# A change to a kernel

A Trainium2 kernel in raw Bass. Each change is traced through the code before it is run; then its result is given, and at the end why.

## The kernel

This version passes the check below. Parts that the changes do not touch are left out, as marked.

~~~python
import concourse.bass as bass
from concourse import mybir
from contextlib import ExitStack
import numpy as np
class Counter:
    def __init__(self, handle, unit=1):
        self.handle, self.unit, self.value = handle, unit, 0
    def give(self):
        self.value += self.unit
        return self, self.value
class Queue:
    def __init__(self, counter):
        self.steps, self.counter = [], counter
    def do(self, make, *marks, counter=None, quiet=False):
        mark = None if quiet else (counter or self.counter).give()
        self.steps.append((make, marks, mark))
        return mark
    def emit(self, engine):
        reached = {}
        for make, marks, mark in self.steps:
# ... lines 21 to 27 left out
def recurrent_gated_moe(nc: bass.Bass, x, w13t, w2t, router_wt, router_b, gate_wt, gate_b_row, state_wt, input_wt,
                        state_b, input_b, rec_at, out_wt, out_b_row, ln_w, ln_b, out, x_parts_dram, y_dram, ys_dram):
# ... lines 30 to 32 left out
    P = 128
    T, D = x.shape
    KD = D // P
    NT = T // P
    E = router_wt.shape[2]
    N = rec_at.shape[0]
    F = w2t.shape[0]
    TOPK = 4
    ROUTE_SCALE = 2.5
    EPS = 1e-5
    BT = 4
    NB = NT // BT
    BW = BT * P
    G = P // N
    L = 16
    C = BW // L
    SEQS = 2
    XS, WS = 16.0, 64.0
    DESCALE = 1.0 / (XS * WS)
    NBLK = T * TOPK // P + E
    NPAIR = NBLK // 2
    WG, W2 = KD * 2 * F, D
    WE = 2 * WG + 2 * W2
    STAGES = 4
    SPLIT3 = ((0, 0), (0, 1), (1, 0))
    ctx = ExitStack()
    with ctx:
        def sb(name, shape, dt=f32):
            return ctx.enter_context(nc.sbuf_tensor(name, shape, dt))
        def sem(name, unit=1):
            return Counter(ctx.enter_context(nc.semaphore(name)), unit)
# ... lines 64 to 66 left out
        w_shared = sb("w_shared", [P, WE], f16)
        w_stage = sb("w_stage", [P, STAGES, WG + W2])
        xT = sb("xT", [P, 2, KD, T], f16)
        xn_f = sb("xn_f", [P, BT, D])
        xn_parts = sb("xn_parts", [P, 2, BT, 2, D], f16)
        zn_f = sb("zn_f", [P, BT, D])
        zn_parts = sb("zn_parts", [P, BT, 2, D], f16)
        zT = sb("zT", [P, 2, KD, BW], f16)
# ... lines 75 to 87 left out
        lnw_sb = sb("lnw_sb", [P, KD])
        lnb_sb = sb("lnb_sb", [P, KD])
        router_f = sb("router_f", [P, KD, E])
        router_p = sb("router_p", [P, 2, KD, E], f16)
        router_bias = sb("router_bias", [P, E])
        gate_p = sb("gate_p", [P, 2, KD, D], f16)
        state_pad = sb("state_pad", [P, 2, KD, 2 * P - N], f16)
# ... lines 95 to 99 left out
        H = [sb(f"H{i}", [P, C, L]) for i in range(2)]
# ... lines 101 to 110 left out
        h_parts = sb("h_parts", [P, 2, 2, 2, F], f16)
# ... lines 112 to 126 left out
        chosen_before = scratch_of((NB + 1) * E // 2, "p (b e) -> p b e", dt=f16, e=E)
# ... lines 128 to 159 left out
        def stage_of(width, pattern=None, **dims):
            v = stages[:, used[0]:used[0] + width]
            used[0] += width
            assert used[0] <= STAGES * (WG + W2)
            return v.rearrange(pattern, **dims) if pattern else v
        gate_f = stage_of(KD * D, "p (k d) -> p k d", k=KD)
        state_f = stage_of(2 * KD * N, "p (i k n) -> p i k n", i=2, k=KD)
        state_rep = stage_of(KD * G * N, "p (k g n) -> p k g n", k=KD, g=G)
        state_sum = stage_of(KD * N, "p (k n) -> p k n", k=KD)
        state_w = stage_of(KD * N, "p (k n) -> p k n", k=KD)
# ... lines 170 to 172 left out
        sh_silu = xn_parts[:, 0, 0:2, :, :].rearrange("p b i d -> p (b i d)").bitcast(f32)
        sh_h = xn_parts[:, 0, 2:4, :, :].rearrange("p b i d -> p (b i d)").bitcast(f32)
        sh_parts = xn_parts[:, 1, 0:2, :, :].rearrange("p b i d -> p b (i d)")
        sh_y = xn_f[:, :, :].rearrange("p (s b) d -> p s b d", s=2)
# ... lines 177 to 182 left out
        XG_RING, YS_RING = 6, 4
        xT_flat = xT[:, :, :, :].rearrange("p i k t -> p (i k t)")
# ... lines 185 to 190 left out
        FIN_RING = 8
        fin_ring = w_all[:, :, :].rearrange("p e w -> p (e w)")[:, 0:FIN_RING * 2 * (TOPK + 1) * D].bitcast(f32)\
            .rearrange("p (r k d) -> p r k d", r=FIN_RING, k=TOPK + 1)
        bank = [ctx.enter_context(nc.psum_tensor(f"bank{i}", [P, 512], f32)) for i in range(8)]
        s_pe, s_act, s_dve, s_pool = sem("pe_done"), sem("act_done"), sem("dve_done"), sem("pool_done")
        pe, act, dve, pool, sync = Queue(s_pe), Queue(s_act), Queue(s_dve), Queue(s_pool), Queue(None)
        def load(dst, src, name, *marks, queue=None):
            return (queue or sync).do(lambda e: e.dma_start(dst, src), *marks, counter=sem(name, 16))
# ... lines 199 to 221 left out
        for j, cmp in enumerate((ALU.is_ge, ALU.is_gt)):
# ... lines 223 to 236 left out
        s_bd = sem("rec_in", 16)
        for g in range(G):
            rec_in = sync.do(lambda e, g=g: e.dma_start(rec_bd[g * N:(g + 1) * N, g * N:(g + 1) * N], rec_at), z[3],
                             counter=s_bd)
        r_hi = dve.do(lambda e: e.tensor_scalar(router_p[:, 0, :, :], router_f[:, :, :], WS, None, ALU.mult), router_in)
        r_lo = dve.do(lambda e: e.scalar_tensor_tensor(out=router_p[:, 1, :, :], in0=router_f[:, :, :], scalar=WS,
                                                       in1=router_p[:, 0, :, :], op0=ALU.mult, op1=ALU.subtract), r_hi)
        stage_free, w_ready, staged = [()] * STAGES, {}, {}
        s_w13 = [sem(f"w13_in{i}", 16) for i in range(STAGES)]
        s_w2 = [sem(f"w2_in{i}", 16) for i in range(STAGES)]
        ORDER_E = (E, *range(E))
        def load_weights(n):
            e_idx, i = ORDER_E[n], n % STAGES
            staged[n] = (
                sync.do(lambda q: q.dma_start(stage[i][:, 0:WG], w13t[:, e_idx, :]), *stage_free[i], counter=s_w13[i]),
                sync.do(lambda q: q.dma_start(stage[i][:, WG:WG + W2], w2t[:, e_idx, :]), *stage_free[i], counter=s_w2[i]))
        def split_weights(n):
            e_idx, st = ORDER_E[n], stage[n % STAGES]
            dst = w_shared[:, :] if e_idx == E else w_all[:, e_idx, :]
            marks = []
            for hi, lo, src in ((dst[:, 0:WG], dst[:, WG:2 * WG], st[:, 0:WG]),
                                (dst[:, 2 * WG:2 * WG + W2], dst[:, 2 * WG + W2:WE], st[:, WG:WG + W2])):
                w = act.do(lambda q, src=src: q.activation(src, src, ACT.Copy, scale=WS), *staged[n])
                h = act.do(lambda q, hi=hi, src=src: q.activation(hi, src, ACT.Copy), w)
                marks.append(pool.do(lambda q, hi=hi, lo=lo, src=src: q.tensor_tensor(lo, src, hi, ALU.subtract), h))
            stage_free[n % STAGES], w_ready[e_idx] = (marks[1],), (h, marks[1])
            if n + STAGES <= E:
# ... lines 264 to 270 stand in the diff
            for n in range(q * SB, (q + 1) * SB):
                st = dve.do(lambda e, n=n: e.bn_stats(stats[:, n, :], x_sb[:, n, :]), x_in[n // XL])
            for n in range(q * SB, (q + 1) * SB):
                mv = dve.do(lambda e, n=n: e.bn_aggr(mean_var[:, n, :], stats[:, n, :]), st)
            v = mean_var[:, r, 1]
            a = dve.do(lambda e: e.tensor_scalar(var2[:, 0, r], v, 1.0, EPS, ALU.mult, ALU.add), mv)
            b = dve.do(lambda e: e.tensor_scalar(var2[:, 1, r], v, 1.0 + EPS, EPS * EPS, ALU.mult, ALU.add), mv)
            stats_of[q] = act.do(lambda e: e.activation(root2[:, :, r], var2[:, :, r], ACT.Sqrt), a, b)
        def norm_scale(q):
            r = slice(q * SB, (q + 1) * SB)
            y = dve.do(lambda e: e.reciprocal(rstd2[:, :, r], root2[:, :, r]), stats_of[q])
            y = dve.do(lambda e: e.tensor_tensor(newton[:, :, r], rstd2[:, :, r], rstd2[:, :, r], ALU.mult), y)
            y = dve.do(lambda e: e.tensor_tensor(newton[:, :, r], newton[:, :, r], var2[:, :, r], ALU.mult), y)
            y = dve.do(lambda e: e.tensor_scalar(newton[:, :, r], newton[:, :, r], -0.5 * XS, 1.5 * XS, ALU.mult, ALU.add), y)
            rstd_ready.append(dve.do(lambda e: e.tensor_tensor(rstd2[:, :, r], rstd2[:, :, r], newton[:, :, r], ALU.mult), y))
        TP = [bank[0], bank[1]]
        tp = {"n": 0, "free": [(), ()]}
        def transposed(src_of, dst, ready, engine, *extra):
            s = tp["n"] % 2
            tb = TP[s][:, :].bitcast(f16)
            for j in range(2 * BT):
                t = pe.do(lambda e, j=j: e.transpose(tb[:, j * P:(j + 1) * P], src_of(j), ident_h[:, :]),
                          idh, *ready, *tp["free"][s], quiet=j < 2 * BT - 1)
            view = tb.rearrange("p (k t) -> p k t", k=KD) if len(dst.shape) == 3 else tb
            copy = (lambda e: e.activation(dst, view, ACT.Copy)) if engine is act else (lambda e: e.tensor_copy(dst, view))
            ev = engine.do(copy, t, *extra)
            tp["free"][s], tp["n"] = (ev,), tp["n"] + 1
            return t, ev
        ROUTE = [bank[2], bank[7]]
        parts_free, xf_free, xT_ready, xp_out, xn_made = [(), ()], [(), ()], {}, [], {}
        s_xp = [sem(f"x_parts_out{i}", 16) for i in range(2)]
        xp_view = x_parts_dram.rearrange("(n p) (i d) -> p n i d", p=P, i=2)
        def x_norm(b):
            ready, s = rstd_ready[b * BT // SB], b % 2
            xf = (xn_f, zn_f)[s]
            for i in range(BT):
                nx = dve.do(lambda e, n=b * BT + i, i=i: e.tensor_scalar(xf[:, i, :], x_sb[:, n, :], mean_var[:, n, 0:1],
                                                                         rstd2[:, 0, n:n + 1], ALU.subtract, ALU.mult),
                            ready, *xf_free[s])
            xh = act.do(lambda e: e.activation(xn_parts[:, s, :, 0, :], xf[:, :, :], ACT.Copy), nx, *parts_free[s])
            xl = pool.do(lambda e: e.tensor_tensor(xn_parts[:, s, :, 1, :], xf[:, :, :], xn_parts[:, s, :, 0, :],
                                                   ALU.subtract), xh, *parts_free[s])
            xf_free[s], xn_made[b] = (xl,), (xh, xl)
            xp_out.append(sync.do(lambda e: e.dma_start(xp_view[:, b * BT:(b + 1) * BT, :, :], xn_parts[:, s, :, :, :]), xl,
                                  counter=s_xp[s]))
        def x_transpose(b):
            s, made = b % 2, []
            for part in range(2):
                t, ev = transposed(lambda j, part=part: xn_parts[:, s, j % BT, part, (j // BT) * P:(j // BT + 1) * P],
                                   xT[:, part, :, b * BW:(b + 1) * BW], (xn_made[b][part],), dve if part else act)
                made.append(ev)
            parts_free[s] = (t, xp_out[b])
            xT_ready[b] = tuple(made)
        R, RANK = {"scored": {}}, bank[3]
        def route_batch(b):
            cols = slice(b * BT * E, (b + 1) * BT * E)
            order = [(pa, pw, k) for k in range(KD) for pa in range(2) for pw in range(2)]
            for n in range(b * BT, (b + 1) * BT):
                for j, (pa, pw, k) in enumerate(order):
                    rt = pe.do(lambda e, n=n, j=j, pa=pa, pw=pw, k=k:
                               e.matmul(ROUTE[b % 2][:, n * E:(n + 1) * E], xT[:, pa, k, n * P:(n + 1) * P],
                                        router_p[:, pw, k, :], start=j == 0, stop=j == len(order) - 1),
                               *xT_ready[b], r_lo, *R["scored"].get(b - 2, ()), quiet=j < len(order) - 1)
            R["sc"] = act.do(lambda e: e.activation(scores[:, :, :].rearrange("p n e -> p (n e)")[:, cols], ROUTE[b % 2][:, cols],
                                                    ACT.Sigmoid, scale=DESCALE), rt)
# ... lines 336 to 349 left out
                iota_e[:, None, :].to_broadcast([P, BT * TOPK, E]), ALU.is_equal), m, iotas[1])
            def add(out_, a, c, *marks):
                return dve.do(lambda e: e.tensor_tensor(out_, a, c, ALU.add), *marks)
            m = add(chosen_2[:, :, :, :], chosen[:, r, 0:2, :], chosen[:, r, 2:4, :], m)
            any_ = add(chosen_any[:, r, :], chosen_2[:, :, 0, :], chosen_2[:, :, 1, :], m)
            m = add(chosen_2[:, 0:2, 0, :], chosen_any[:, first:first + 2, :], chosen_any[:, first + 2:first + 4, :], any_)
            m = add(chosen_batch if b else chosen_before[:, 1, :], chosen_2[:, 0, 0, :], chosen_2[:, 1, 0, :], m)
            if b:
                m = add(chosen_before[:, b + 1, :], chosen_before[:, b, :], chosen_batch, m)
            R["before", b + 1], R["any", b] = m, any_
        def rank_batch(b):
            first = b * BT
            out_of = RANK[:, first * E:(first + BT) * E]
            pe.do(lambda e: e.matmul(out_of, before_h[:, :], chosen_any[:, first:first + BT, :].rearrange("p n e -> p (n e)"),
                                     start=True, stop=False), R["any", b], before_ready, quiet=True)
            if b:
                pe.do(lambda e: e.matmul(out_of.rearrange("p (t e) -> p t e", e=E), ones_h[:, :],
                                         chosen_before[:, b:b + 1, :].to_broadcast([P, BT, E]), start=False, stop=False),
                      R["before", b], ones_ready[2], quiet=True)
            for i in range(BT - 1):
                R["rank"] = pe.do(lambda e, i=i: e.matmul(
# ... lines 371 to 384 stand in the diff
                route_batch(b - 2)
            if b < NB:
                split_weights(b)
            if 0 <= b - 4 < NB:
# ... lines 389 to 436 stand in the diff
                      R["before", NB])
            m = dve.do(lambda e: e.tensor_scalar(count_i[0:E, 0:1], SMALL[0:E, 0:1], float(P - 1), None, ALU.add), c)
            m = dve.do(lambda e: e.tensor_scalar(count_i[0:E, 1:2], count_i[0:E, 0:1], 7, None,
                                                 ALU.arith_shift_right), m)
            m = dve.do(lambda e: e.tensor_copy(nblk_f[0:E, :], count_i[0:E, 1:2]), m)
            nb = dve.do(lambda e: e.tensor_copy(nblk_h[0:E, :], nblk_f[0:E, 0:1].to_broadcast([E, P])), m)
            pe.do(lambda e: e.matmul(SMALL[:, 32:32 + E], nblk_h[0:E, :], tri_h[:, 1, :], start=True, stop=True), nb,
                  tri_ready, quiet=True)
            be = pe.do(lambda e: e.matmul(SMALL[0:E, 64:65], tri_h[:, 0, :], nblk_h[0:E, 0:1], start=True, stop=True))
            bs = dve.do(lambda e: e.tensor_copy(blk_start[:, :], SMALL[:, 32:32 + E]), be)
            be = dve.do(lambda e: e.tensor_copy(blk_end[0:E, :], SMALL[0:E, 64:65]), be)
            R["slot_e"] = dve.do(lambda e: e.scalar_tensor_tensor(
                out=slot_e[:, :, :], in0=blk_start[:, None, :].to_broadcast([P, NT, E]), scalar=float(P),
                in1=RANK[:, :].rearrange("p (n e) -> p n e", e=E), op0=ALU.mult, op1=ALU.add), bs, R["rank"])
            d = dve.do(lambda e: e.tensor_scalar(ended[0:E, :], iota_blk[0:E, :], blk_end[0:E, 0:1], None, ALU.is_ge), be)
            R["eb"] = pe.do(lambda e: e.matmul(SMALL[0:1, 128:128 + NBLK], ones_col[0:E, :], ended[0:E, :], start=True,
                                               stop=True), d, ones_ready[0])
        def pick(dst, src, ready):
            m = dve.do(lambda e: e.tensor_tensor(picked[:, :, :, :], chosen[:, :, :, :],
                                                 src[:, :, None, :].to_broadcast([P, NT, TOPK, E]), ALU.mult), ready)
# ... lines 457 to 466 left out
        def table_tile(n):
# ... lines 468 to 470 left out
            hi = dve.do(lambda e: e.tensor_tensor(hi_hot[:, r, :, :], iota_4[:, :, :], each(slot_hi, NBLK), ALU.is_equal),
                        R["slots"], iotas[0], *hot_free[r])
            lo = dve.do(lambda e: e.tensor_tensor(lo_hot[:, r, :, :], iota_4[:, 0:P, :], each(slot_lo, P), ALU.is_equal),
                        R["slots"], *hot_free[r])
            lo = dve.do(lambda e: e.tensor_tensor(lo_hot[:, r, :, :], lo_hot[:, r, :, :], each(entry_h, P), ALU.mult), lo,
                        entry_ready)
            for k in range(TOPK):
                m = pe.do(lambda e, k=k: e.matmul(TABLE[:, 0:NBLK], lo_hot[:, r, :, k], hi_hot[:, r, :, k],
                                                  start=n == 0 and k == 0, stop=n == NT - 1 and k == TOPK - 1),
                          hi, lo, quiet=k < TOPK - 1)
            hot_free[r] = (m,)
            R["table"] = m
        def finish_table():
            m = dve.do(lambda e: e.tensor_copy(rows_f[:, :], TABLE[:, 0:NBLK]), R["table"])
            a = dve.do(lambda e: e.scalar_tensor_tensor(out=empty[:, :], in0=rows_f[:, :], scalar=0.0, in1=pad_row[:, :],
                                                        op0=ALU.is_equal, op1=ALU.mult), m, iotas[3])
# ... lines 487 to 496 left out
        def pick_weights(i):
            q = NT // 4
            r = slice(i * q, (i + 1) * q)
            m = dve.do(lambda e: e.tensor_tensor(picked[:, r, :, :], chosen[:, r, :, :],
                                                 scores[:, r, None, :].to_broadcast([P, q, TOPK, E]), ALU.mult), R["table"])
# ... lines 502 to 504 left out
        def route_weights():
# ... lines 506 to 508 left out
            m = dve.do(lambda e: e.tensor_tensor(topk_w[:, :, :], topk_w[:, :, :],
                                                 norm[:, :, None].to_broadcast([P, NT, TOPK]), ALU.mult), m)
            R["weights"] = dve.do(lambda e: e.tensor_scalar(topk_w[:, :, :], topk_w[:, :, :], ROUTE_SCALE / WS, None,
                                                            ALU.mult), m)
        MID = P - N
        def load_small():
            free = tuple(m for marks in stage_free for m in marks)
            gate_in = load(gate_f, gate_wt, "gate_in", *free)
            state_in = load(state_f[:, 0, :, :], state_wt, "state_in", *free)
            input_in = load(state_f[:, 1, :, :], input_wt, "input_in", *free)
            gb_in = load(bias_in[:, 0, :], gate_b_row, "gb_in", *free)
            ob_in = load(bias_in[:, 1, :], out_b_row, "ob_in", *free)
            R["small"] = (gate_in, state_in, input_in, gb_in, ob_in)
        def state_weights():
# ... lines 523 to 525 left out
            srep = dve.do(lambda e: e.tensor_copy(state_rep[:, :, :, :],
                                                  state_sum[:, :, None, :].to_broadcast([P, KD, G, N])), ssum)
            for k in range(KD):
                sw = dve.do(lambda e, k=k: e.tensor_scalar(state_w[:, k, :], state_sum[:, k, :], lnw_sb[:, k:k + 1], WS,
                                                           ALU.mult, ALU.mult), ssum, lnw_in)
            hi = dve.do(lambda e: e.tensor_copy(state_pad[:, 0, :, MID:P], state_w[:, :, :]), sw, z[4])
            R["state_w"] = dve.do(lambda e: e.tensor_tensor(state_pad[:, 1, :, MID:P], state_w[:, :, :],
                                                            state_pad[:, 0, :, MID:P], ALU.subtract), hi)
            for k in range(KD):
                mm = pe.do(lambda e, k=k: e.matmul(SMALL[:, 0:1], state_rep[:, k, :, :].rearrange("p g n -> p (g n)"),
                                                   lnb_sb[:, k:k + 1], start=k == 0, stop=k == KD - 1), srep, lnb_in, R["experts"])
# ... lines 537 to 539 left out
        def bias_weights():
            gate_in, _, _, gb_in, ob_in = R["small"]
            for k in range(KD):
                mm = pe.do(lambda e, k=k: e.matmul(TABLE[0:1, 0:D], lnb_sb[:, k:k + 1], gate_f[:, k, :], start=k == 0,
                                                   stop=k == KD - 1), gate_in, lnb_in, R["tokens"], R["rows"])
            b0 = dve.do(lambda e: e.tensor_tensor(bias_f[:, 0, :], bias_in[:, 0, :], TABLE[0:1, 0:D], ALU.add), gb_in, mm)
            R["bias_0"] = b0
            b1 = dve.do(lambda e: e.tensor_scalar(bias_f[:, 0, :], bias_f[:, 0, :], 1.0 / DESCALE, None, ALU.mult), b0)
            last = dve.do(lambda e: e.tensor_scalar(bias_f[:, 1, :], bias_in[:, 1, :], 1.0 / DESCALE, None, ALU.mult),
                          ob_in)
            s_br = sem("bias_rows_in", 16)
            for j in range(3):
                part = dve.do(lambda e, j=j: e.tensor_copy(bias_part[:, j, :, :], bias_f[:, :, :]), b1, last)
                if j < 2:
                    last = dve.do(lambda e, j=j: e.tensor_tensor(bias_f[:, :, :], bias_f[:, :, :], bias_part[:, j, :, :],
                                                                 ALU.subtract), part)
                R["bias_rows"] = sync.do(lambda e, j=j: e.dma_start(bias_rows[j:j + 1, :, :], bias_part[:, j, :, :]), part,
                                         counter=s_br)
            R["gate_bias_product"] = mm
        def gate_weights():
            mm = R["gate_bias_product"]
            for k in range(KD):
                gw = dve.do(lambda e, k=k: e.tensor_scalar(gate_f[:, k, :], gate_f[:, k, :], lnw_sb[:, k:k + 1], WS,
                                                           ALU.mult, ALU.mult), mm, lnw_in)
            hi = dve.do(lambda e: e.tensor_copy(gate_p[:, 0, :, :], gate_f[:, :, :]), gw)
            R["gate_w"] = dve.do(lambda e: e.tensor_tensor(gate_p[:, 1, :, :], gate_f[:, :, :], gate_p[:, 0, :, :],
                                                           ALU.subtract), hi)
        U, GATE = bank[6], bank[7]
        Z = {"f": xf_free[1], "parts": (), "T": (), "gate": ()}
        gate_ready = {}
        def z_norm(b):
            ready = rstd_ready[b * BT // SB]
            for i in range(BT):
                Z["zn"] = dve.do(lambda e, n=b * BT + i, i=i: e.tensor_scalar(
                    zn_f[:, i, :], x_sb[:, n, :], mean_var[:, n, 0:1], rstd2[:, 1, n:n + 1], ALU.subtract, ALU.mult),
                    ready, *Z["f"])
        def z_hi(b):
            Z["hi"] = act.do(lambda e: e.activation(zn_parts[:, :, 0, :], zn_f[:, :, :], ACT.Copy), Z["zn"], *Z["parts"])
        def z_lo(b):
            lo = dve.do(lambda e: e.tensor_tensor(zn_parts[:, :, 1, :], zn_f[:, :, :], zn_parts[:, :, 0, :],
                                                  ALU.subtract), Z["hi"], *Z["parts"])
            Z["f"], Z["made"] = (lo,), (Z["hi"], lo)
        def z_transpose(b, part):
            t, ev = transposed(lambda j: zn_parts[:, j % BT, part, (j // BT) * P:(j // BT + 1) * P], zT[:, part, :, :],
                               (Z["made"][part],), act if part == 0 else dve, *Z["T"])
            Z["parts"] = (t,)
            Z.setdefault("ev", []).append(ev)
        def z_input(b):
            ready, Z["ev"] = tuple(Z["ev"][-2:]), []
            Z["ready"] = ready
            steps = [(k, pz, pw) for k in range(KD) for pz, pw in SPLIT3]
            for j, (k, pz, pw) in enumerate(steps):
                R["u"] = pe.do(lambda e, j=j, k=k, pz=pz, pw=pw:
                               e.matmul(U[:, :], state_pad[:, pw, k, MID - b * N:MID - b * N + P], zT[:, pz, k, :],
                                        start=b == 0 and j == 0, stop=b == NB - 1 and j == len(steps) - 1),
                               *ready, R["state_w"], R["state_bias"], quiet=j < len(steps) - 1)
        def z_gate(b, half):
            for i2 in range(2):
                i = half * 2 + i2
                steps = [(k, pz, pw) for k in range(KD) for pz, pw in SPLIT3]
                for j, (k, pz, pw) in enumerate(steps):
                    pe.do(lambda e, i=i, i2=i2, j=j, k=k, pz=pz, pw=pw:
                          e.matmul(GATE[:, i2 * D:(i2 + 1) * D], zT[:, pz, k, i * P:(i + 1) * P], gate_p[:, pw, k, :],
                                   start=j == 0, stop=False), R["gate_w"], R["bias_0"], *Z["ready"], *Z["gate"],
                          quiet=True)
                gm = pe.do(lambda e, i2=i2: e.matmul(GATE[:, i2 * D:(i2 + 1) * D], ones_row3[:, :], bias_rows[:, 0, :],
                                                     start=False, stop=True), R["bias_rows"], ones_ready[1])
            n = b * BT + half * 2
            gs = act.do(lambda e: e.activation(mix_sb[:, n:n + 2, :].rearrange("p n d -> p (n d)"), GATE[:, :],
                                               ACT.Tanh, scale=0.5 * DESCALE), gm, R["weights"])
            Z["gate"], Z["T"] = (gs,), (gm,)
            gate_ready[n] = gate_ready[n + 1] = gs
        def u_done():
            R["u_sb"] = act.do(lambda e: e.activation(u_sb[:, :, :].rearrange("p c j -> p (c j)"), U[:, :], ACT.Identity,
                                                      bias=state_bias[:, 0:1], scale=DESCALE), R["u"], R["state_bias"])
        SP = [bank[6], bank[7]]
        scan = {"tanh": None, "n": 0, "start": None, "free": None}
        def scan_step(p, j):
            if scan["free"] is None:
                scan["free"] = [(R["u_sb"],), Z["gate"]]
            n = scan["n"]
            sp, first = SP[n % 2], p == 0 and j == 0
            a = pe.do(lambda e: e.matmul(sp[:, 0:C], ident_f[:, :], u_sb[:, :, j], start=True, stop=first), idf,
                      R["u_sb"], *scan["free"][n % 2])
# ... lines 624 to 628 left out
            scan["tanh"], scan["n"], scan["free"][n % 2] = t, n + 1, (t,)
        def scan_shift(p):
            n = scan["n"]
            sp = SP[n % 2]
            m = pe.do(lambda e: e.matmul(sp[:, 0:1], shift_f[:, :], H[p][:, C - 1:C, L - 1], start=True, stop=True),
                      shift_ready, scan["tanh"], *scan["free"][n % 2])
            dve.do(lambda e: e.tensor_copy(start[p][:, 1:C], H[p][:, 0:C - 1, L - 1]), scan["tanh"])
            b = dve.do(lambda e: e.tensor_copy(start[p][:, 0:1], sp[:, 0:1]), m)
            scan["n"], scan["start"], scan["free"][n % 2] = n + 1, b, (b,)
        def scan_check():
# ... lines 639 to 642 left out
            m = pe.do(lambda e: e.matmul(sp[0:1, 0:1], differ_max[:, :], ones_col[:, :], start=True, stop=True), d,
                      ones_ready[0], *scan["free"][n % 2])
            R["flag"] = dve.do(lambda e: e.tensor_copy(flag[:, :], sp[0:1, 0:1]), m)
        GU, HT, YP = [bank[2], bank[3]], bank[4], bank[5]
        s_xg = [sem(f"x_gathered{i}", 16) for i in range(XG_RING)]
        s_ys = [sem(f"y_scattered{i}", 16) for i in range(YS_RING)]
        M = {"gathered": {}, "xg_read": {}, "xT": {}, "gu": {}, "gu_free": {}, "h": {}, "ht_free": (), "yp_free": (),
             "scattered": {}, "down": {}, "ys": {}, "hf": {}, "htc": {}, "hT": {}}
        expert_value = {}
        def gather(n):
            free = (M["xg_read"][n - XG_RING],) if n >= XG_RING else (shared["last"], *xp_out)
            for j in range(2):
                M["gathered"][n] = pool.do(lambda e, j=j: e.indirect_dma_start(
                    out=x_ring[:, n % XG_RING, j, :], out_offset=None, in_=x_parts_dram,
                    in_offset=bass.IndirectOffsetOnAxis(ap=token_of[:, 2 * n + j:2 * n + j + 1], axis=0)),
                    R["tokens"], *free, counter=s_xg[n % XG_RING])
        def scatter(n):
            for j in range(2):
                M["scattered"][n] = pool.do(lambda e, j=j: e.indirect_dma_start(
                    out=y_dram, out_offset=bass.IndirectOffsetOnAxis(ap=row_of[:, 2 * n + j:2 * n + j + 1], axis=0),
                    in_=y_ring[:, n % YS_RING, j, :], in_offset=None), R["rows"], M["ys"][n],
                    counter=s_ys[n % YS_RING])
        VL = 8
        def load_experts(b0):
            def make(e):
# ... lines 668 to 670 left out
                for i, v in enumerate(values):
                    expert_value[b0 + i] = v
                return loads[-1]
            pe.do(make, R["experts"], quiet=True)
        def pair_x(n):
            s = n % 2
            free = (M["gu"][n - 2],) if n >= 2 else (shared["last"],)
            t, M["xT"][n] = transposed(lambda j: x_ring[:, n % XG_RING, j // 4, (j % 4) * P:(j % 4 + 1) * P],
                                       xg_T[:, s, :], (M["gathered"][n],), dve, *free)
            M["xg_read"][n] = t
        def pair_up(n):
            gu = GU[n % 2]
            for j in range(2):
# ... lines 684 to 686 left out
                steps = [(k, px, pw) for k in range(KD) for px, pw in SPLIT3]
                for i, (k, px, pw) in enumerate(steps):
                    M["gu"][n] = pe.do(lambda e, b=b, j=j, i=i, k=k, px=px, pw=pw: e.matmul(
                        gu[:, j * 2 * F:(j + 1) * 2 * F],
                        xg_T[:, n % 2, ((j * 2 + px) * KD + k) * P:((j * 2 + px) * KD + k + 1) * P],
                        w_all[:, bass.ds(expert_value[b], 1), pw * WG + k * 2 * F:pw * WG + (k + 1) * 2 * F],
                        start=i == 0, stop=i == len(steps) - 1), M["xT"][n], *all_w,
                        *M["gu_free"].get(n - 2, gu_first), quiet=i < len(steps) - 1)
            gv = gu[:, :].rearrange("p (b f) -> p b f", b=2)
            sg = act.do(lambda e: e.activation(silu_sb[:, n % 2, :, :], gv[:, :, 0:F], ACT.Silu, scale=DESCALE),
                        M["gu"][n], *M["hf"].get(n - 2, ()))
            hf = dve.do(lambda e: e.scalar_tensor_tensor(out=h_sb[:, n % 2, :, :], in0=gv[:, :, F:2 * F], scalar=DESCALE,
                                                         in1=silu_sb[:, n % 2, :, :], op0=ALU.mult, op1=ALU.mult), sg,
                        *M["hf"].get(n - 2, ()))
            M["gu_free"][n] = (hf,)
        def pair_split(n):
            hf, = M["gu_free"][n]
            hh = act.do(lambda e: e.activation(h_parts[:, n % 2, :, 0, :], h_sb[:, n % 2, :, :], ACT.Copy), hf,
                        *M["htc"].get(n - 2, ()))
            hl = dve.do(lambda e: e.tensor_tensor(h_parts[:, n % 2, :, 1, :], h_sb[:, n % 2, :, :],
                                                  h_parts[:, n % 2, :, 0, :], ALU.subtract), hh)
            M["h"][n], M["hf"][n] = (hh, hl), (hl,)
        def pair_h(n):
            tb = HT[:, :].bitcast(f16)
            for q in range(4):
                t = pe.do(lambda e, q=q: e.transpose(tb[:, q * P:(q + 1) * P], h_parts[:, n % 2, q // 2, q % 2, :],
                                                     ident_h[:, :]), *M["h"][n], *M["ht_free"], quiet=q < 3)
            M["htc"][n] = (t,)
            c = dve.do(lambda e: e.tensor_copy(hT_sb[:, n % 2, :, :, :].rearrange("p b i f -> p (b i f)"), tb[:, 0:4 * P]),
                       t, *((M["down"][n - 2],) if n >= 2 else ()))
            M["ht_free"], M["hT"][n] = (c,), c
        def pair_down(n):
            for j in range(2):
                for i, (ph, pw) in enumerate(SPLIT3):
                    m = pe.do(lambda e, b=2 * n + j, j=j, i=i, ph=ph, pw=pw: e.matmul(
                        YP[:, j * D:(j + 1) * D], hT_sb[:, n % 2, j, ph, :],
                        w_all[:, bass.ds(expert_value[b], 1), 2 * WG + pw * W2:2 * WG + (pw + 1) * W2],
                        start=i == 0, stop=i == 2), M["hT"][n], *M["yp_free"], quiet=not (i == 2 and j == 1))
            M["down"][n] = m
            r = n % YS_RING
            free = (M["scattered"][n - YS_RING],) if n >= YS_RING else ()
            y = act.do(lambda e: e.activation(y_ring[:, r, :, :].rearrange("p b d -> p (b d)"), YP[:, :], ACT.Copy),
                       m, *free)
            M["yp_free"], M["ys"][n] = (y,), y
# ... lines 731 to 769 left out
        def general_recurrence():
            for q, steps in ((pe, fallback_pe), (act, fallback_act), (dve, fallback_dve)):
                q.do(steps, quiet=True)
        O = {"free": [(), ()]}
        Hv = [H_p[:, i, :, :].rearrange("p c j -> p (c j)") for i in range(2)]
        def out_weights():
            outw_in = sync.do(lambda e: e.dma_start(zn_f[:, 1, :], out_wt), *Z["f"], counter=sem("outw_in", 16))
            zero = pool.do(lambda e: e.memset(outw_p[:, :, :, :], 0.0), shared["last"])
            hi = dve.do(lambda e: e.tensor_scalar(outw_c[:, 0, :], zn_f[:, 1, :], WS, None, ALU.mult), outw_in)
            lo = dve.do(lambda e: e.scalar_tensor_tensor(out=outw_c[:, 1, :], in0=zn_f[:, 1, :], scalar=WS,
                                                         in1=outw_c[:, 0, :], op0=ALU.mult, op1=ALU.subtract), hi)
            s_ow = sem("outw_placed", 16)
            for g in range(G):
                O["w"] = sync.do(lambda e, g=g: e.dma_start(outw_p[g * N:(g + 1) * N, :, g, :],
                                                            outw_c[g * N:(g + 1) * N, :, :]), lo, zero, counter=s_ow)
        def state_parts():
            hh = act.do(lambda e: e.activation(H_p[:, 0, :, :], H[1][:, :, :], ACT.Copy, scale=XS), R["flag"])
            O["h"] = (hh, dve.do(lambda e: e.scalar_tensor_tensor(out=H_p[:, 1, :, :], in0=H[1][:, :, :], scalar=XS,
                                                                  in1=H_p[:, 0, :, :], op0=ALU.mult, op1=ALU.subtract), hh))
        def out_mix(n):
            ob, g, i = SP[n % 2], n // BT, n % BT
            for j, (ph, pw) in enumerate(SPLIT3):
                pe.do(lambda e, j=j, ph=ph, pw=pw, ob=ob, g=g, i=i:
                      e.matmul(ob[:, 0:D], Hv[ph][:, i * P:(i + 1) * P], outw_p[:, pw, g, :], start=j == 0, stop=False),
                      *O["h"], O["w"], *O["free"][n % 2], quiet=True)
            om = pe.do(lambda e, ob=ob: e.matmul(ob[:, 0:D], ones_row3[:, :], bias_rows[:, 1, :], start=False, stop=True),
                       R["bias_rows"])
            q = dve.do(lambda e: e.tensor_scalar(xn_f[:, n % BT, :], x_sb[:, n, :], mean_var[:, n, 0:1],
                                                 rstd2[:, 0, n:n + 1], ALU.subtract, ALU.mult),
                       *shared["y_free"][0], *shared["y_free"][1], *O.get(("q", n - BT), ()))
            a = dve.do(lambda e: e.scalar_tensor_tensor(out=mix_sb[:, n, :], in0=mix_sb[:, n, :], scalar=1.0,
                                                        in1=ob[:, 0:D], op0=ALU.add, op1=ALU.mult), om, gate_ready[n])
            O["free"][n % 2] = (a,)
            O["mix", n] = dve.do(lambda e: e.scalar_tensor_tensor(
                out=mix_sb[:, n, :], in0=mix_sb[:, n, :], scalar=0.5 * DESCALE * XS, in1=xn_f[:, n % BT, :], op0=ALU.mult,
# ... lines 805 to 828 stand in the diff
        for b in range(NB):
            side += [(1.2, z_norm, b), (0.5, z_hi, b), (1.0, z_lo, b), (1.0, z_transpose, b, 0), (1.0, z_transpose, b, 1),
                     (2.6, z_input, b), (2.8, z_gate, b, 0), (2.8, z_gate, b, 1)]
        side += [(0.5, u_done)]
        for p in range(2):
            side += [(1.0, scan_step, p, j) for j in range(L)] + [(0.5, scan_shift, p)]
        side += [(0.5, out_weights), (0.5, scan_check), (2.0, general_recurrence), (1.0, state_parts)]
        side += [(1.4, out_mix, n) for n in range(NT)]
        whole, spent = sum(step[0] for step in side), 0.0
        def beside(share):
            nonlocal spent
            while side and spent < share * whole:
                cost, step, *args = side.pop(0)
                step(*args)
                spent += cost
        AHEAD = XG_RING - 2
        for n in range(AHEAD):
            gather(n)
        pair_x(0)
        pair_x(1)
        pair_up(0)
# ... lines 850 to 867 left out
        all_scattered = [M["scattered"][n] for n in range(NPAIR - YS_RING, NPAIR)]
        s_yin = [sem(f"y_in{i}", 16) for i in range(FIN_RING)]
        y_view = y_dram[0:T * TOPK, :].rearrange("(n p k) d -> p n k d", p=P, k=TOPK)
        s_out = [sem(f"out_stored{i}", 16) for i in range(FIN_RING)]
        o_view = out.rearrange("(n p) d -> p n d", p=P)
        last_pe = M["down"][NPAIR - 1]
        stored, y_in, finished = {}, {}, []
        def load_results(n):
            r = n % FIN_RING
            free = (stored[n - FIN_RING],) if n >= FIN_RING else (last_pe,)
            sync.do(lambda e: e.dma_start(fin_ring[:, r, TOPK, :], ysh_view[:, n, :]),
                    *shared["y_free"][0], *shared["y_free"][1], *free, counter=s_yin[r])
            y_in[n] = sync.do(lambda e: e.dma_start(fin_ring[:, r, 0:TOPK, :], y_view[:, n, :, :]), *all_scattered,
                              counter=s_yin[r])
        def result(n):
            r = n % FIN_RING
            acc, c = fin_ring[:, r, TOPK, :], y_in[n]
            for k in range(TOPK):
                c = dve.do(lambda e, k=k: e.scalar_tensor_tensor(
                    out=acc, in0=fin_ring[:, r, k, :], scalar=topk_w[:, n, k:k + 1], in1=acc, op0=ALU.mult, op1=ALU.add),
                    c, R["weights"])
            sg = act.do(lambda e: e.activation(acc, acc, ACT.Silu), c)
            m = pool.do(lambda e: e.tensor_tensor(acc, acc, mix_sb[:, n, :], ALU.mult), sg, O["mix", n])
            finished.append((n, acc, m))
        def store(n, acc, m):
            m = dve.do(lambda e: e.scalar_tensor_tensor(out=acc, in0=acc, scalar=1.0 / XS, in1=x_sb[:, n, :], op0=ALU.mult,
                                                        op1=ALU.add), m)
            stored[n] = act.do(lambda e: e.dma_start(o_view[:, n, :], acc), m, counter=s_out[n % FIN_RING])
# ... lines 896 to 906 left out
        for n in range(NT - FIN_RING, NT):
            sync.do(lambda e: e.nop(), stored[n], quiet=True)
# ... lines 909 to 924 left out
def kernel(**inputs):
# ... lines 926 to 928 left out
    P = 128
    B, S, D = a["L0_attn_x"].shape
# ... lines 931 to 965 left out
~~~

## The check

Each version is built for the chip and then run in the instruction-level simulator with its race detector on. The run must end, and the outputs must be finite and agree with the reference within bounds. A version can fail by a data race, a semaphore race, a deadlock, NaN or inf, wrong values, a read of memory that it has not written, or a refusal by the build. The simulator fills memory that was never written with NaN and refuses most reads of bytes that still belong to an earlier tile.

## Change 1, to the kernel above

~~~diff
--- before.py
+++ after.py
@@ -264,7 +264,7 @@
                 load_weights(n + STAGES)
         for n in range(STAGES):
             load_weights(n)
-        SB = NT // 2
+        SB = NT // 4
         rstd_ready, stats_of = [], {}
         def norm_stats(q):
             r = slice(q * SB, (q + 1) * SB)
@@ -371,14 +371,60 @@
                     RANK[:, (first + i + 1) * E:(first + BT) * E].rearrange("p (t e) -> p t e", e=E), ones_h[:, :],
                     chosen_any[:, first + i:first + i + 1, :].to_broadcast([P, BT - 1 - i, E]), start=False,
                     stop=i == BT - 2), ones_ready[2], quiet=i < BT - 2)
+        SG, SU, SY = bank[4], bank[5], [bank[0], bank[1]]
+        shared = {"free": [(), ()], "up_free": (), "parts_read": (), "h": (), "y_free": [(), ()], "out": []}
+        s_sy = [sem(f"shared_y_out{i}", 16) for i in range(2)]
+        ysh_view = ys_dram.rearrange("(n p) d -> p n d", p=P)
+        def shared_up(b):
+            for half, bk in ((0, SG), (1, SU)):
+                steps = [(k, px, pw) for k in range(KD) for px, pw in SPLIT3]
+                for j, (k, px, pw) in enumerate(steps):
+                    m = pe.do(lambda e, half=half, bk=bk, j=j, k=k, px=px, pw=pw:
+                              e.matmul(bk[:, :], w_shared[:, pw * WG + (2 * k + half) * F:pw * WG + (2 * k + half + 1) * F],
+                                       xT[:, px, k, b * BW:(b + 1) * BW], start=j == 0, stop=j == len(steps) - 1),
+                              *w_ready[E], *xT_ready[b], *shared["up_free"], quiet=j < len(steps) - 1)
+                if half == 0:
+                    sg = act.do(lambda e: e.activation(sh_silu, SG[:, :], ACT.Silu, scale=DESCALE), m, *shared["up_free"], *xp_out[-2:])
+            shared["up"] = (m, sg)
+        def shared_hidden(b):
+            m, sg = shared["up"]
+            hf = dve.do(lambda e: e.scalar_tensor_tensor(out=sh_h, in0=SU[:, :], scalar=DESCALE, in1=sh_silu,
+                                                         op0=ALU.mult, op1=ALU.mult), m, sg, *shared["h"])
+            shared["up_free"] = (hf,)
+            hh = act.do(lambda e: e.activation(sh_parts[:, 0, :], sh_h, ACT.Copy), hf, *shared["parts_read"])
+            shared["h"] = (hh, pool.do(lambda e: e.tensor_tensor(sh_parts[:, 1, :], sh_h, sh_parts[:, 0, :], ALU.subtract),
+                                       hh))
+        def shared_down(b):
+            for half, bk in enumerate(SY):
+                for i2 in range(2):
+                    i = half * 2 + i2
+                    for j, (ph, pw) in enumerate(SPLIT3):
+                        m = pe.do(lambda e, i=i, i2=i2, j=j, ph=ph, pw=pw, bk=bk:
+                                  e.matmul(bk[:, i2 * D:(i2 + 1) * D], sh_parts[:, ph, i * P:(i + 1) * P],
+                                           w_shared[:, 2 * WG + pw * W2:2 * WG + (pw + 1) * W2], start=j == 0,
+                                           stop=j == 2), *shared["h"], *tp["free"][0], *tp["free"][1],
+                                  *shared["free"][half], quiet=not (i2 == 1 and j == 2))
+                ev = act.do(lambda e, half=half, bk=bk: e.activation(sh_y[:, half, :, :],
+                                                                     bk[:, :].rearrange("p (b d) -> p b d", b=2),
+                                                                     ACT.Copy, scale=1.0 / WS), m,
+                            *shared["y_free"][half], *xf_free[0])
+                o = sync.do(lambda e, half=half: e.dma_start(ysh_view[:, b * BT + half * 2:b * BT + half * 2 + 2, :],
+                                                             sh_y[:, half, :, :]), ev, counter=s_sy[half])
+                shared["y_free"][half] = (o,)
+                shared["free"][half] = (ev,)
+            shared["last"], shared["parts_read"] = m, (m,)
         norm_stats(0)
         norm_stats(1)
         norm_scale(0)
         for b in range(NB + 4):
+            if b >= NB + 2:
+                shared_up(b - NB - 2)
             if b < NB:
                 x_norm(b)
-            if b == 0:
-                norm_scale(1)
+            if b < 2:
+                norm_stats(b + 2)
+            if b < 3:
+                norm_scale(b + 1)
             if 0 <= b - 1 < NB:
                 x_transpose(b - 1)
             if 0 <= b - 2 < NB:
@@ -389,48 +435,10 @@
                 choose_batch(b - 4)
             if 0 <= b - 5:
                 rank_batch(b - 5)
+            if b >= NB + 2:
+                shared_hidden(b - NB - 2)
+                shared_down(b - NB - 2)
         rank_batch(NB - 1)
-        SG, SU = bank[4], bank[5]
-        shared = {"free": (), "y_free": [(), ()], "out": []}
-        s_sy = [sem(f"shared_y_out{i}", 16) for i in range(2)]
-        ysh_view = ys_dram.rearrange("(n p) d -> p n d", p=P)
-        def shared_up(b):
-            for half, bk in ((0, SG), (1, SU)):
-                steps = [(k, px, pw) for k in range(KD) for px, pw in SPLIT3]
-                for j, (k, px, pw) in enumerate(steps):
-                    m = pe.do(lambda e, half=half, bk=bk, j=j, k=k, px=px, pw=pw:
-                              e.matmul(bk[:, :], w_shared[:, pw * WG + (2 * k + half) * F:pw * WG + (2 * k + half + 1) * F],
-                                       xT[:, px, k, b * BW:(b + 1) * BW], start=j == 0, stop=j == len(steps) - 1),
-                              *w_ready[E], *xT_ready[b], *shared["free"], quiet=j < len(steps) - 1)
-                if half == 0:
-                    sg = act.do(lambda e: e.activation(sh_silu, SG[:, :], ACT.Silu, scale=DESCALE), m, *xp_out[-2:])
-            shared["up"] = (m, sg)
-        def shared_hidden(b):
-            m, sg = shared["up"]
-            hf = dve.do(lambda e: e.scalar_tensor_tensor(out=sh_h, in0=SU[:, :], scalar=DESCALE, in1=sh_silu,
-                                                         op0=ALU.mult, op1=ALU.mult), m, sg)
-            hh = act.do(lambda e: e.activation(sh_parts[:, 0, :], sh_h, ACT.Copy), hf)
-            shared["h"] = (hh, pool.do(lambda e: e.tensor_tensor(sh_parts[:, 1, :], sh_h, sh_parts[:, 0, :], ALU.subtract),
-                                       hh))
-        def shared_down(b):
-            frees = []
-            for half, bk in ((0, SG), (1, SU)):
-                for i2 in range(2):
-                    i = half * 2 + i2
-                    for j, (ph, pw) in enumerate(SPLIT3):
-                        m = pe.do(lambda e, i=i, i2=i2, j=j, ph=ph, pw=pw, bk=bk:
-                                  e.matmul(bk[:, i2 * D:(i2 + 1) * D], sh_parts[:, ph, i * P:(i + 1) * P],
-                                           w_shared[:, 2 * WG + pw * W2:2 * WG + (pw + 1) * W2], start=j == 0,
-                                           stop=j == 2), *shared["h"], quiet=not (i2 == 1 and j == 2))
-                ev = act.do(lambda e, half=half, bk=bk: e.activation(sh_y[:, half, :, :],
-                                                                     bk[:, :].rearrange("p (b d) -> p b d", b=2),
-                                                                     ACT.Copy, scale=1.0 / WS), m,
-                            *shared["y_free"][half], *xf_free[0])
-                o = sync.do(lambda e, half=half: e.dma_start(ysh_view[:, b * BT + half * 2:b * BT + half * 2 + 2, :],
-                                                             sh_y[:, half, :, :]), ev, counter=s_sy[half])
-                shared["y_free"][half] = (o,)
-                frees.append(ev)
-            shared["free"], shared["last"] = tuple(frees), m
         SMALL, TABLE = bank[6], bank[7]
         def route_blocks():
             c = pe.do(lambda e: e.matmul(SMALL[0:E, 0:1], chosen_before[:, NB, :], ones_h[:, 0:1], start=True, stop=True),
@@ -805,24 +813,24 @@
                 op1=ALU.add), a, q)
             O["q", n] = (O["mix", n],)
         route_blocks()
-        shared_up(0)
         route_slots()
-        shared_hidden(0)
+        ahead = NB + 4 - (NB + 2)
         for n in range(NT):
             table_tile(n)
-            if n % 4 == 0:
-                shared_down(n // 4)
-            b = 1 + n // 4
-            if n % 4 == 1 and b < NB:
+            b = ahead + n // 5
+            if n % 5 == 0 and b < NB:
                 shared_up(b)
-            if n % 4 == 3 and b < NB:
+            if n % 5 == 3 and b < NB:
                 shared_hidden(b)
+            if n % 5 == 1 and ahead < b <= NB:
+                shared_down(b - 1)
             if n % 3 == 0 and NB + n // 3 <= E:
                 split_weights(NB + n // 3)
         finish_table()
         all_w = w_ready[E - 1]
         gu_first = (R["sc"], R["slot_e"])
-        M["yp_free"], M["ht_free"] = shared["free"], shared["free"]
+        M["yp_free"], M["ht_free"] = shared["up_free"], shared["up_free"]
+        tp["free"] = list(shared["free"])
         load_small()
         side = [(1.5, pick_weights, i) for i in range(4)] + [(1.5, route_weights)]
         side += [(2.5, state_weights), (5.0, bias_weights), (1.5, gate_weights)]
~~~

### Trace

1. The diff, in order.
 - `SB = NT // 4`: size of a statistics group. It touches `stats`, `mean_var`, `var2`, `root2`, `newton`, `rstd2` and the indices of `rstd_ready` and `x_in`.
 - The shared expert's three functions move above the batch loop. `shared_down` now writes `SY = [bank[0], bank[1]]`, and the `shared` dict gains `up_free`, `parts_read`, `h` and a per-half `free`.
 - The batch loop adds `norm_stats(b + 2)`, `norm_scale(b + 1)`, and shared batches at `b >= NB + 2`.
 - The old definitions are removed.
 - The table loop gets a new schedule. `yp_free` and `ht_free` become `up_free`, and `tp["free"]` is reset from `shared["free"]`.

2. Sizes. `sh_y` splits `BT = 4` rows into two halves, and `bk[:, i2 * D:(i2 + 1) * D]` with two parts in 512 columns suggests D = 256, KD = 2. `state_pad[..., MID - b * N:...]` places batch b at row offset b*N, so NB matches G. The input sizes are not printed. NT = 32, NB = 8 fits the split schedule: `NB + n // 3 <= E` must reach n = E inside `range(NT)`, which gives E up to 18, and the 512 columns of `RANK` viewed as NT by E give E = 16. The trips below use NT = 32, NB = 8, SB = 8.

3. Are all groups normalised before use? `rstd_ready[b * BT // SB]` becomes `rstd_ready[b // 2]`.
 - Before the loop: stats 0 and 1, then scale 0.
 - b=0: `x_norm(0)` uses entry 0; then stats 2, scale 1.
 - b=1: `x_norm(1)` uses entry 0; then stats 3, scale 2.
 - b=2: `x_norm(2)`; then scale 3.
 - b=3: `x_norm(3)` uses entry 1; batches 4 to 7 use entries 2 and 3.
 Each `norm_scale(q)` follows `norm_stats(q)`, so `stats_of[q]` exists. `z_norm(b)` also indexes 0..3. Slices are `q*8:(q+1)*8`, disjoint and covering 32. `mv` waits for the last `st`; the Trainium skill's PSUM page says VectorE's queue is strict FIFO, and a wait on the last increment needs all the earlier increments too. The newton chain waits at each step. Closed.

4. Do all new names exist at first use? `tp`, `xp_out`, `xf_free`, `parts_free` and `xT_ready` are defined above. `w_ready[E]` is set by `split_weights(0)` at b=0, since `ORDER_E` begins with E. The first `shared_up(0)` is at b=10, after `x_transpose(7)` at b=8, so `xT_ready[0]` and `[1]` exist. The lambdas capture the parameter `b`, and the loop variables `half`, `bk`, `i`, `i2`, `j` are bound as defaults.

5. Which batches run where? b=10 gives up, hidden, down of 0; b=11 the same of 1. `ahead = 2`. In the table loop:
 - n=0: up(2). n=1: b=2, `ahead < b` false. n=3: hidden(2).
 - n=5: b=3, up(3). n=6: down(2). n=8: hidden(3).
 - n=10: b=4, up(4). n=11: `2 < 4 <= 8`, down(3). n=13: hidden(4). n=15: b=5, up(5). It goes on so to n=25: up(7), n=26: down(6), n=28: hidden(7), n=31: b=8, down(7).
 Every batch gets each function once. up(3) comes before down(2), but hidden(2) at n=3 has already consumed `shared["up"]`, and down(2) at n=6 still reads `shared["h"]` of hidden(2). Closed.

6. Can up(3) damage batch 2's banks or `sh_silu`? Its matmuls on SG and SU wait `*shared["up_free"]`, the `hf` of batch 2. That `hf` reads SU and waits for `sg`, which read SG. The next `sg` also waits `up_free`, so `sh_silu` is not overwritten while `hf` reads it. Closed for both banks 4 and 5.

7. Can hidden(3) damage what hidden(2) or down(2) reads? `hf` writes `sh_h` after `*shared["h"]`, meaning both the ScalarE copy and the GpSimd subtraction of the previous batch. `hh` writes `sh_parts[:, 0]` after `hf` and `*shared["parts_read"]`, the last matmul of the previous down. The GpSimd write of `sh_parts[:, 1]` waits for `hh`, which carries that order. The previous GpSimd read of `sh_parts[:, 0]` is covered through `hf`. Closed by those three waits.

8. Are `xn_parts` and `xn_f` free at b=10, earlier than before? The aliases cover slot 0 entirely and part of slot 1. The first `sg` waits `m`, a matmul queued after all transposes; the TensorE page says matmuls start and complete in program order, and a transpose is a matmul. It also waits `xp_out[-2:]`, the DMAs of batches 6 and 7, one on each `s_xp`, whose final values include batches 0 to 5. `hf` follows `sg`, `hh` follows `hf`. `sh_y` over `xn_f` waits `*xf_free[0]`, the `xl` of batch 6, the last user; batch 7 is in `zn_f`. What `scratch_of` lies over is left out; nothing printed puts it over these buffers.

9. Banks 0 and 1: do down's matmuls meet a transpose evacuation? They wait `*tp["free"][0], *tp["free"][1]`, the `ev` of the last two evacuations, taken after the sixteenth `transposed`. On batch 1 and later they also wait `*shared["free"][half]`, the ScalarE `ev` that read this bank. A PE write against an engine read of one bank and quadrant is the collision the PSUM page warns of; both readers are waited for. ScalarE reading bank 0 while PE writes bank 1 is another bank. Two groups share a bank, but they run one after the other: the second `start` clears bits only after the first group's `stop`, so no later accumulation loses its sum.

10. Handing the banks back. `tp["free"] = list(shared["free"])` is `[(ev0,), (ev1,)]`, indexed by s like the banks: half 0 is bank 0, s 0. `tp["n"]` is 16 after the batches, so `pair_x(0)` takes bank 0 and waits for down(7)'s evacuation. No `transposed` call falls between the loop's down calls and this line. `YP = bank[5]` and `HT = bank[4]` take `up_free`, the `hf` of batch 7: it read bank 5, and bank 4's reader `sg` came before it. `pair_h` unpacks `*M["ht_free"]` and `up_free` is a flat tuple. Closed.

11. Semaphores: `s_sy[half]` gets one DMA per batch. `ev` waits `*shared["y_free"][half]`, so the next DMA on that counter is issued only after the previous one fully landed; a value 16k is met by one set of increments. The final `y_free` is 128 on each, awaited by `load_results` and `out_mix`.

12. Does anything wait on the removed order? `shared["last"]` is the final matmul of down(7), after up(7) on the PE queue, so `gather` into `x_ring` and the `outw_p` memset keep their guard over earlier xT reads. Visible uses of `shared["free"]` are all converted.

13. Can the new order lock up? At b=10 PE holds up(0), rank(5), down(0); DVE holds choose(6), then hf; ScalarE holds `sg`, then hh and the evacuations; sync gets the stores. Every wait passed as a mark names one created earlier in the Python order, and all queues are filled in that order, so no cycle can form among these queues by those waits.

14. Operands: the ScalarE evacuation reads PSUM fp32 and writes SBUF; GpSimd touches only SBUF; each matmul output stays in one bank. These forms are unchanged apart from the bank. No SBUF is added.

15. Weighing. No fault was found. The riskiest access is `shared_down` writing banks 0 and 1, closed by `*tp["free"][0], *tp["free"][1]` on entry and `tp["free"] = list(shared["free"])` on exit. What remains is aliasing in lines left out, such as the scratch region against `xn_f`. The forecast is that the version passes.

Verdict before the run: it passes the check (chance of passing: 90 in 100).

### Result

The version passed the check.

## Why change 1 passed

A near version failed with a data race:

~~~text
RaceCondition: Single-core race (core 0)
WRITE(xn_parts) without proper synchronization with prior op READ(xn_parts) which is Pool instruction #55, but this WRITE is only synchronized with Pool instructions through #52.
Prior Instruction I-12786 :  PL TensorTensor wait:S[act_done]>=74 out=[dt.float16@xn_parts_set+2560:[[4096, 128], [1, 512]]] in=[dt.float32@xn_parts_set+512:[[2048, 128], [1, 512]], dt.float16@xn_parts_set+2048:[[4096, 128], [1, 512]]] op=AluOpType.subtract  update:S[pool_done]++1
[cut]
~~~

From that version to this one:

~~~diff
--- before.py
+++ after.py
@@ -373,5 +373,5 @@
                     stop=i == BT - 2), ones_ready[2], quiet=i < BT - 2)
         SG, SU, SY = bank[4], bank[5], [bank[0], bank[1]]
-        shared = {"free": [(), ()], "up_free": (), "parts_read": (), "y_free": [(), ()], "out": []}
+        shared = {"free": [(), ()], "up_free": (), "parts_read": (), "h": (), "y_free": [(), ()], "out": []}
         s_sy = [sem(f"shared_y_out{i}", 16) for i in range(2)]
         ysh_view = ys_dram.rearrange("(n p) d -> p n d", p=P)
@@ -390,5 +390,5 @@
             m, sg = shared["up"]
             hf = dve.do(lambda e: e.scalar_tensor_tensor(out=sh_h, in0=SU[:, :], scalar=DESCALE, in1=sh_silu,
-                                                         op0=ALU.mult, op1=ALU.mult), m, sg)
+                                                         op0=ALU.mult, op1=ALU.mult), m, sg, *shared["h"])
             shared["up_free"] = (hf,)
             hh = act.do(lambda e: e.activation(sh_parts[:, 0, :], sh_h, ACT.Copy), hf, *shared["parts_read"])
~~~

The order could most easily have broken at `sh_h`, one buffer shared by all batches. `shared_hidden(b)` writes it on VectorE, and the GpSimd subtraction of the previous batch may still be reading it.

For batches 1 and 2 the wait on `m` happens to protect: `shared_up(b)` follows `shared_down(b - 1)` on the PE queue, and that down waited for `*shared["h"]`. Batch 3 is the first that differs. The new loop issues `shared_up(3)` at n=5, `shared_down(2)` at n=6 and `shared_hidden(3)` at n=8, so `m, sg` no longer imply that the subtraction of batch 2 ended. The added `*shared["h"]` on `hf` supplies that order directly.

The near version lacks exactly this wait. Its message names a Pool subtraction as the prior reader; its fp32 input at offset 512 is `sh_h` and its fp16 input at 2048 is `sh_parts[:, 0, :]`. The printed part of the message does not name the writing instruction. The repair adds a wait to `hf` alone, and the printed code leaves `hf` of batch 3, since `hh` also waits for `parts_read`, a down matmul that had waited for the subtraction. The old schedule always put down before the next up. The deciding rule comes from the code and the message: separate queues are ordered only by waits.

On a chip. No chip run of this version is shown, and a pass in the simulator leaves that open.

The trace in hindsight. The forecast was right. Step 7 decided it: it closed the rewrite of `sh_h` with `*shared["h"]`, the wait whose absence made the near version race. Step 5 had already found the order that makes the wait necessary, up(3) before down(2), though the two steps were not joined.

Step 15 named the writes to banks 0 and 1 as the riskiest access, and the near version raced at `sh_h` instead.

Step 2 inferred D = 256; the message's row of 4096 fp16 elements, 2 × 4 × 2 × D, confirms it. NT = 32 and NB = 8 remain inferred, as the input sizes are not printed. Step 8 left open what `scratch_of` lies over, in left-out lines; the pass settles that doubt for the simulator only.

To carry over. When a change issues the next batch's first matmuls before the previous batch's last ones, recheck each single-buffered intermediate for a reader on another engine that was covered only through the old matmul order, and look for a direct wait on that reader.
